# A change to a kernel

A Trainium2 kernel in raw Bass. Each change is traced through the code before it is run; then its result is given, and at the end why.

## The inputs

From the reference program:

~~~python
kernel_name = 'mk_dlrm_tower_d1_rec_r8_7ca2cd'
~~~

The reference program's inputs, by name, type and shape:

~~~text
dense_ctx: float32 [512, 16]
ids: int32 [512, 24]
tbl_0: float32 [1000, 16]
tbl_1: float32 [1000, 16]
tbl_2: float32 [1000, 16]
tbl_3: float32 [1000, 16]
tbl_4: float32 [125000, 16]
tbl_5: float32 [1250, 16]
tbl_6: float32 [1000, 16]
tbl_7: float32 [1000, 16]
tbl_8: float32 [1250, 16]
tbl_9: float32 [1250, 16]
tbl_10: float32 [1000, 16]
tbl_11: float32 [12500, 16]
tbl_12: float32 [12500, 16]
tbl_13: float32 [125000, 16]
tbl_14: float32 [1000, 16]
tbl_15: float32 [1000, 16]
tbl_16: float32 [12500, 16]
tbl_17: float32 [12500, 16]
tbl_18: float32 [1000, 16]
tbl_19: float32 [1000, 16]
tbl_20: float32 [125000, 16]
tbl_21: float32 [12500, 16]
tbl_22: float32 [1250, 16]
tbl_23: float32 [125000, 16]
W_top1: float32 [208, 512]
b_top1: float32 [512]
W_top2: float32 [512, 256]
b_top2: float32 [256]
W_top3: float32 [256, 1]
L0_rec_W0: float32 [576, 64]
L0_rec_W1: float32 [1536, 64]
L0_rec_W2: float32 [1536, 64]
~~~

## The kernel

This version passes the check below.

~~~python
from contextlib import ExitStack
import numpy as np
import concourse.bass as bass
from concourse import mybir
B, F, D = 512, 24, 16
H = 64
SMALL = 4
SIZES = [16] * SMALL + [32] * 14
UNITS = len(SIZES)
STARTS = [sum(SIZES[:u]) for u in range(UNITS)]
LAST = UNITS - 1
SWITCH = 5
WARM = 10
FIRST_STORES = 3
EARLY_STORES = {3: 5, 4: 6, 5: 7, 6: 8}
LATE_STORES = {0: 3, 1: 4, 6: 9, 7: 10, 8: 11, 9: 12, 10: 13, 11: 14, 12: 15, 13: 16, 14: 17}
UB = max(SIZES)
NS = UB // 2 * D
NU = 2 * NS
U, V, I, J = 8, 16, 3, 4
ROW = UB * I * D
BO = 16
BY_V, BY_U = I + 1, I
COLS = B * F // 128
AXB, RXB, X0B = 4, 3, 4
GB = 8
FH = F // 2
GC = (FH + 1) * GB
M1, M2 = 512, 256
Q1, Q2 = M1 // 128, M2 // 128
BODY = STARTS[LAST]
def dlrm_tower(nc, table, ids, dense_t, w0a, w0b, w1, w2, wt1, bt1, wt2, bt2, wt3,
               sel, eye, mask, x0_rows, out):
    f32, i32 = mybir.dt.float32, mybir.dt.int32
    ALU, ACT, AX = mybir.AluOpType, mybir.ActivationFunctionType, mybir.AxisListType
    def products(u, i):
        return I * u + i + 1
    def landed(u, buffers, transfers):
        return 16 * transfers * (u // buffers + 1)
    with ExitStack() as ctx:
        def sb(name, shape, dt=f32):
            return ctx.enter_context(nc.sbuf_tensor(name, shape, dt))
        def psum(name, shape):
            return ctx.enter_context(nc.psum_tensor(name, shape, f32))
        def sem(name):
            return ctx.enter_context(nc.semaphore(name))
        ids_sb = sb("ids_sb", [128, 2, COLS], i32)
        idx_sb = sb("idx_sb", [128, COLS], i32)
        w0a_sb = sb("w0a_sb", [128, I, H])
        w0b_sb = sb("w0b_sb", [128, I, H])
        w0_sb = sb("w0_sb", [128, I, H])
        w1_sb = sb("w1_sb", [128, I, J, H])
        w2_sb = sb("w2_sb", [128, FH, H])
        wt1a_sb = sb("wt1a_sb", [128, M1])
        wt1b_sb = sb("wt1b_sb", [H + D, M1])
        wt2_sb = sb("wt2_sb", [128, Q1, M2])
        wt3_sb = sb("wt3_sb", [128, Q2])
        bt1_sb = sb("bt1_sb", [128, Q1])
        bt2_sb = sb("bt2_sb", [128, Q2])
        sel_sb = sb("sel_sb", [128, 2, 128])
        eye_sb = sb("eye_sb", [128, 128])
        mask_sb = sb("mask_sb", [128, GB])
        emb = sb("emb", [128, COLS, D])
        ax = sb("ax", [128, AXB, ROW])
        rx = sb("rx", [128, RXB, ROW])
        x0i = sb("x0i", [F * UB // GB, X0B, GB * D])
        z1 = sb("z1", [128, 2, I, NU])
        x1_sb = sb("x1_sb", [128, 2, NS])
        z2 = sb("z2", [128, 2, I, J * NU])
        x2_sb = sb("x2_sb", [128, NS])
        x2t = sb("x2t", [128, 2, 128])
        bd = sb("bd", [128, 2, 4, 2, FH + 1, GB])
        g_sb = sb("g_sb", [128, FH + 1, B])
        s1 = sb("s1", [128, B // 2])
        in_a = sb("in_a", [128, B])
        in_b = sb("in_b", [H + D, B])
        h1 = z2[:, 0, 0].rearrange("p (q b) -> p q b", q=Q1)
        h2 = z2[:, 0, 1, 0:Q2 * B].rearrange("p (q b) -> p q b", q=Q2)
        y_sb = sb("y_sb", [1, B])
        ring = psum("ring", [128, 4, 512])
        x1_ps = psum("x1_ps", [128, 512])
        x2_ps = psum("x2_ps", [128, 512])
        ps6 = psum("ps6", [128, 512])
        ps7 = psum("ps7", [128, 512])
        ids_in, mask_in, w0_in, consts_in, w1_in, w_in = (
            sem("ids_in"), sem("mask_in"), sem("w0_in"), sem("consts_in"), sem("w1_in"), sem("w_in"))
        idx_ready = sem("idx_ready")
        gathered = [sem("gathered_%d" % u) for u in range(UNITS)]
        stored = [sem("stored_%d" % u) for u in range(UNITS)]
        ax_in = [sem("ax_in_%d" % b) for b in range(AXB)]
        rx_in = [sem("rx_in_%d" % b) for b in range(RXB)]
        x0i_in = [sem("x0i_in_%d" % b) for b in range(X0B)]
        w0_ready = sem("w0_ready")
        z1_done, l1_done, x1_copied, s1_done = sem("z1_done"), sem("l1_done"), sem("x1_copied"), sem("s1_done")
        rep_done, z2_done, l2_done, x2_copied = sem("rep_done"), sem("z2_done"), sem("l2_done"), sem("x2_copied")
        x0_turned, x2_turned, x2t_copied, bd_done = (
            sem("x0_turned"), sem("x2_turned"), sem("x2t_copied"), sem("bd_done"))
        g_done, g_copied = sem("g_done"), sem("g_copied")
        in_ready_v = sem("in_ready_v")
        z3_done, z3_ready_v, z3_ready_a = sem("z3_done"), sem("z3_ready_v"), sem("z3_ready_a")
        h1_done, h1_ready_v, h1_ready_a = sem("h1_done"), sem("h1_ready_v"), sem("h1_ready_a")
        h2_done, h2_ready_v, h2_ready_a = sem("h2_done"), sem("h2_ready_v"), sem("h2_ready_a")
        y_done, y_ready, y_out = sem("y_done"), sem("y_ready"), sem("y_out")
        block = ctx.enter_context(nc.Block())
        def rows_of(u):
            m = SIZES[u] * D
            return x0_rows[u][0:F * m].rearrange("(f m) -> f m", m=m)
        def store(eng, u):
            n = SIZES[u]
            nb = n // BO
            eng.wait_ge(gathered[u], 16 * I * nb)
            first = STARTS[u] * F // 128
            src = emb[:, first:first + I * nb].rearrange("p (i b) d -> p i (b d)", i=I)
            dst = x0_rows[u][0:F * n * D].rearrange("(i p x) -> p i x", i=I, x=nb * D)
            eng.dma_start(dst, src).then_inc(stored[u], 16)
        @block.sync
        def _(sp):
            def load(u):
                m = SIZES[u] * D
                rows = rows_of(u)
                def by_v(i, first, end):
                    row = 8 * i + first if 8 * i + first < F else 0
                    src = rows[row:row + end - first].rearrange("v (a n) -> v a n", a=1)
                    sp.dma_start(rx[first * U:end * U, u % RXB, i * m:(i + 1) * m],
                                 src.to_broadcast([end - first, U, m])).then_inc(rx_in[u % RXB], 16)
                def by_u(i):
                    src = rows[i * U:(i + 1) * U].rearrange("(a u) n -> a u n", a=1)
                    sp.dma_start(ax[:, u % AXB, i * m:(i + 1) * m],
                                 src.to_broadcast([V, U, m])).then_inc(ax_in[u % AXB], 16)
                sp.wait_ge(stored[u], 16)
                if u >= RXB:
                    sp.wait_ge(z1_done, u - RXB + 1)
                by_v(0, 0, V)
                by_v(1, 0, V)
                by_v(2, 0, U)
                by_v(2, U, V)
                if u >= AXB:
                    sp.wait_ge(z2_done, products(u - AXB, I - 1))
                for i in range(I):
                    by_u(i)
                if u >= X0B:
                    sp.wait_ge(x0_turned, u - X0B + 1)
                k = F * SIZES[u] // GB
                sp.dma_start(x0i[0:k, u % X0B], rows.rearrange("f (q n) -> (f q) n", n=GB * D))\
                    .then_inc(x0i_in[u % X0B], 16)
            sp.dma_start(ids_sb[:], ids).then_inc(ids_in, 16)
            sp.dma_start(w0a_sb[:], w0a).then_inc(w0_in, 16)
            sp.dma_start(w0b_sb[:], w0b).then_inc(w0_in, 16)
            sp.dma_start(mask_sb[:], mask).then_inc(mask_in, 16)
            sp.dma_start(sel_sb[:], sel).then_inc(consts_in, 16)
            sp.dma_start(eye_sb[:], eye).then_inc(consts_in, 16)
            sp.dma_start(w1_sb[:], w1).then_inc(w1_in, 16)
            for u in range(UNITS):
                load(u)
            for dst, src in ((w2_sb, w2), (wt1a_sb, wt1[0:128]), (wt1b_sb, wt1[128:2 * H + H + D]),
                             (wt2_sb, wt2), (wt3_sb, wt3), (bt1_sb, bt1), (bt2_sb, bt2)):
                sp.dma_start(dst[:], src).then_inc(w_in, 16)
            sp.dma_start(in_b[H:H + D], dense_t).then_inc(w_in, 16)
            sp.wait_ge(y_ready, 2)
            sp.dma_start(out, y_sb[:]).then_inc(y_out, 16)
            sp.wait_ge(y_out, 16)
        @block.gpsimd
        def _(pool):
            pool.wait_ge(idx_ready, 1)
            for u in range(UNITS):
                first = STARTS[u] * F // 128
                for g in range(first, first + I * SIZES[u] // 16):
                    nc.gpsimd.indirect_dma_start(
                        out=emb[:, g, :], out_offset=None, in_=table[:, :],
                        in_offset=bass.IndirectOffsetOnAxis(ap=idx_sb[:, g:g + 1], axis=0),
                    ).then_inc(gathered[u], 16)
        @block.vector
        def _(dve):
            def layer1(u):
                n = SIZES[u]
                m = n * I * D
                dve.wait_ge(rx_in[u % RXB], landed(u, RXB, BY_V))
                dve.wait_ge(ax_in[u % AXB], landed(u, AXB, BY_U))
                if u >= 2:
                    dve.wait_ge(l1_done, u - 1)
                nc.vector.tensor_tensor(z1[:, u % 2, :, 0:n * D],
                                        ax[:, u % AXB, 0:m].rearrange("p (i x) -> p i x", i=I),
                                        rx[:, u % RXB, 0:m].rearrange("p (i x) -> p i x", i=I),
                                        ALU.mult).then_inc(z1_done, 1)
            def layer2(u, i):
                n = SIZES[u]
                if i == 0:
                    dve.wait_ge(rep_done, u + 1)
                    if u >= 2:
                        dve.wait_ge(l2_done, u - 1)
                left = ax[:, u % AXB, i * n * D:(i + 1) * n * D].rearrange("p (a s x) -> p a s x", a=1, s=2)
                left = left.to_broadcast([128, J, 2, n // 2 * D])
                right = ring[:].rearrange("p (s h) (j n) -> p (h j) s n", s=2, j=2)
                nc.vector.tensor_tensor(
                    z2[:, u % 2, i, 0:J * n * D].rearrange("p (j s n) -> p j s n", j=J, s=2),
                    right[:, :, :, 0:n // 2 * D], left, ALU.mult).then_inc(z2_done, 1)
            def s1_by_sample(first, end):
                n = SIZES[first]
                at = slice(STARTS[first], STARTS[end - 1] + n)
                half = slice(at.start // 2, at.stop // 2)
                for s in range(2):
                    cp = nc.vector.tensor_copy(
                        in_a[0:H, at].rearrange("p (u s b) -> p u s b", s=2, b=n // 2)[:, :, s],
                        s1[s * H:(s + 1) * H, half].rearrange("p (u b) -> p u b", b=n // 2))
                return cp
            dve.wait_ge(ids_in, 16)
            nc.vector.tensor_tensor(idx_sb[:], ids_sb[:, 0], ids_sb[:, 1], ALU.add).then_inc(idx_ready, 1)
            dve.wait_ge(w0_in, 32)
            nc.vector.tensor_tensor(w0_sb[:], w0a_sb[:], w0b_sb[:], ALU.add).then_inc(w0_ready, 1)
            layer1(0)
            for u in range(UNITS):
                n = SIZES[u]
                layer2(u, 0)
                layer2(u, 1)
                if u <= SWITCH:
                    layer1(u + 1)
                if u == LAST:
                    dve.wait_ge(s1_done, LAST)
                    s1_by_sample(0, SMALL)
                    s1_by_sample(SMALL, LAST)
                layer2(u, 2)
                if SWITCH <= u < LAST - 1:
                    layer1(u + 2)
                dve.wait_ge(x1_copied, u + 1)
                nc.vector.reduce_sum(s1[:, STARTS[u] // 2:(STARTS[u] + n) // 2],
                                     x1_sb[:, u % 2, 0:n // 2 * D].rearrange("p (b d) -> p b d", d=D), AX.X)\
                    .then_inc(s1_done, 1)
            for first, end, units in ((0, BODY, LAST), (BODY, B, UNITS)):
                dve.wait_ge(g_copied, units)
                nc.vector.tensor_copy(in_a[H:2 * H, first:end], g_sb[H:2 * H, FH, first:end]).then_inc(in_ready_v, 1)
                if first == 0:
                    dve.wait_ge(s1_done, UNITS)
                    s1_by_sample(LAST, UNITS)
            dve.wait_ge(z3_done, 1)
            nc.vector.tensor_copy(in_b[0:H, B // 2:B], x2_ps[H:2 * H, 0:B // 2]).then_inc(z3_ready_v, 1)
            for q in range(1, Q1, 2):
                dve.wait_ge(h1_done, q + 1)
                nc.vector.tensor_scalar(h1[:, q], ring[:, q], bt1_sb[:, q:q + 1], 0.0,
                                        ALU.add, ALU.max).then_inc(h1_ready_v, 1)
            dve.wait_ge(h2_done, 2)
            for c in range(2):
                at = slice(c * B // 2, (c + 1) * B // 2)
                nc.vector.tensor_scalar(h2[:, 1, at], x2_ps[:, at], bt2_sb[:, 1:2], 0.0, ALU.add, ALU.max)\
                    .then_inc(h2_ready_v, 1)
            for c, bank in enumerate((ps6, ps7)):
                dve.wait_ge(y_done, c + 1)
                nc.vector.tensor_copy(y_sb[:, c * B // 2:(c + 1) * B // 2], bank[c * H:c * H + 1, 0:B // 2])\
                    .then_inc(y_ready, 1)
        @block.tensor
        def _(pe):
            def main1(u):
                ns = SIZES[u] // 2 * D
                pe.wait_ge(z1_done, u + 1)
                if u >= 1:
                    pe.wait_ge(x1_copied, u)
                for i in range(I):
                    for s in range(2):
                        mm = nc.tensor.matmul(x1_ps[s * H:(s + 1) * H, 0:ns], w0_sb[:, i],
                                              z1[:, u % 2, i, s * ns:(s + 1) * ns], start=(i == 0), stop=(i == I - 1))
                mm.then_inc(l1_done, 1)
            def replicate(u):
                ns = SIZES[u] // 2 * D
                pe.wait_ge(x1_copied, u + 1)
                if u >= 1:
                    pe.wait_ge(z2_done, products(u - 1, I - 1))
                for jj in range(2):
                    for t in range(4):
                        at = slice(t * 32, (t + 1) * 32)
                        mm = nc.tensor.matmul(ring[:, t, jj * NS:jj * NS + ns], sel_sb[at, jj], x1_sb[at, u % 2, 0:ns],
                                              start=True, stop=True)
                mm.then_inc(rep_done, 1)
            def main2(u, i):
                ns = SIZES[u] // 2 * D
                if i == 0 and u >= 1:
                    pe.wait_ge(x2_copied, u)
                pe.wait_ge(z2_done, products(u, i))
                for j in range(J):
                    for s in range(2):
                        at = slice((2 * j + s) * ns, (2 * j + s + 1) * ns)
                        mm = nc.tensor.matmul(x2_ps[s * H:(s + 1) * H, 0:ns], w1_sb[:, i, j], z2[:, u % 2, i, at],
                                              start=(i == 0 and j == 0), stop=(i == I - 1 and j == J - 1))
                if i == I - 1:
                    mm.then_inc(l2_done, 1)
            def x0_by_column(u):
                k = F * SIZES[u] // GB
                pe.wait_ge(x0i_in[u % X0B], landed(u, X0B, 1))
                if u >= 1:
                    pe.wait_ge(bd_done, u)
                nc.tensor.transpose(ps7[:, 4 * GC:4 * GC + k], x0i[0:k, u % X0B], eye_sb[0:k, 0:k])\
                    .then_inc(x0_turned, 1)
            def x2_by_column(u):
                pe.wait_ge(x2_copied, u + 1)
                if u >= 1:
                    pe.wait_ge(x2t_copied, u)
                for g in range(SIZES[u] // 16):
                    tp = nc.tensor.transpose(ps6[:, g * 128:(g + 1) * 128],
                                             x2_sb[:, g * 128:(g + 1) * 128], eye_sb[:])
                tp.then_inc(x2_turned, 1)
            def outer_sums(u):
                groups = SIZES[u] // 16
                pe.wait_ge(bd_done, min(u + 2, UNITS))
                pe.wait_ge(x2t_copied, u + 1)
                if u >= 1:
                    pe.wait_ge(g_copied, u)
                for s in range(2):
                    for g in range(groups):
                        q = s * groups + g
                        for c in range(2):
                            mm = nc.tensor.matmul(ps7[c * H:(c + 1) * H, q * GC:(q + 1) * GC],
                                                  x2t[:, g, s * H:(s + 1) * H],
                                                  bd[:, u % 2, q, c].rearrange("p k b -> p (k b)"),
                                                  start=True, stop=True)
                mm.then_inc(g_done, 1)
            def mlp_in_a(q, first, end):
                nc.tensor.matmul(ring[:, q, first:end], wt1a_sb[:, q * 128:(q + 1) * 128],
                                 in_a[:, first:end], start=(first == 0), stop=False)
            pe.wait_ge(consts_in, 32)
            pe.wait_ge(w0_ready, 1)
            pe.wait_ge(stored[0], 16)
            for k in range(WARM):
                nc.tensor.matmul(ring[:, k % 4, 0:256], eye_sb[:], sel_sb[:].rearrange("p j n -> p (j n)"),
                                 start=True, stop=True)
            main1(0)
            replicate(0)
            pe.wait_ge(w1_in, 16)
            for u in range(UNITS):
                if u >= 1:
                    main2(u - 1, 2)
                if u >= 2:
                    outer_sums(u - 2)
                x0_by_column(u)
                if SWITCH < u < LAST:
                    main1(u + 1)
                main2(u, 0)
                if u >= 1:
                    x2_by_column(u - 1)
                main2(u, 1)
                if u <= SWITCH:
                    main1(u + 1)
                if u < LAST:
                    replicate(u + 1)
            outer_sums(LAST - 1)
            main2(LAST, 2)
            pe.wait_ge(w_in, 16 * 8)
            pe.wait_ge(in_ready_v, 1)
            mlp_in_a(0, 0, BODY)
            mlp_in_a(1, 0, BODY)
            x2_by_column(LAST)
            mlp_in_a(2, 0, BODY)
            outer_sums(LAST)
            mlp_in_a(3, 0, BODY)
            pe.wait_ge(g_copied, UNITS)
            for k in range(FH):
                for c, bank in enumerate((x1_ps, x2_ps)):
                    mm = nc.tensor.matmul(bank[c * H:(c + 1) * H, 0:B // 2], w2_sb[:, k],
                                          g_sb[:, k, c * B // 2:(c + 1) * B // 2],
                                          start=(k == 0), stop=(k == FH - 1))
            mm.then_inc(z3_done, 1)
            pe.wait_ge(in_ready_v, 2)
            for q in range(Q1):
                mlp_in_a(q, BODY, B)
            pe.wait_ge(z3_ready_a, 1)
            pe.wait_ge(z3_ready_v, 1)
            for q in range(Q1):
                nc.tensor.matmul(ring[:, q], wt1b_sb[:, q * 128:(q + 1) * 128], in_b[:], start=False, stop=True)\
                    .then_inc(h1_done, 1)
            for m, bank in enumerate((x1_ps, x2_ps)):
                for q in range(Q1):
                    if m == 0:
                        pe.wait_ge((h1_ready_a, h1_ready_v)[q % 2], q // 2 + 1)
                    mm = nc.tensor.matmul(bank[:], wt2_sb[:, q, m * 128:(m + 1) * 128], h1[:, q],
                                          start=(q == 0), stop=(q == Q1 - 1))
                mm.then_inc(h2_done, 1)
            pe.wait_ge(h2_ready_a, 1)
            for c, bank in enumerate((ps6, ps7)):
                nc.tensor.matmul(bank[c * H:c * H + 1, 0:B // 2], wt3_sb[:, 0:1], h2[:, 0, c * B // 2:(c + 1) * B // 2],
                                 start=True, stop=False)
            for c, bank in enumerate((ps6, ps7)):
                pe.wait_ge(h2_ready_v, c + 1)
                nc.tensor.matmul(bank[c * H:c * H + 1, 0:B // 2], wt3_sb[:, 1:2], h2[:, 1, c * B // 2:(c + 1) * B // 2],
                                 start=False, stop=True).then_inc(y_done, 1)
        @block.scalar
        def _(act):
            def copy(dst, src):
                return nc.scalar.activation(dst, src, ACT.Copy)
            def x1_copy(u):
                ns = SIZES[u] // 2 * D
                act.wait_ge(l1_done, u + 1)
                if u >= 2:
                    act.wait_ge(rep_done, u - 1)
                    act.wait_ge(s1_done, u - 1)
                copy(x1_sb[:, u % 2, 0:ns], x1_ps[:, 0:ns]).then_inc(x1_copied, 1)
            def x2_copy(u):
                ns = SIZES[u] // 2 * D
                act.wait_ge(l2_done, u + 1)
                if u >= 1:
                    act.wait_ge(x2_turned, u)
                copy(x2_sb[:, 0:ns], x2_ps[:, 0:ns]).then_inc(x2_copied, 1)
            def x2t_copy(u):
                act.wait_ge(x2_turned, u + 1)
                if u >= 1:
                    act.wait_ge(g_done, u)
                m = SIZES[u] // 16 * 128
                copy(x2t[:].rearrange("p g c -> p (g c)")[:, 0:m], ps6[:, 0:m]).then_inc(x2t_copied, 1)
            def bd_build(u):
                q = SIZES[u] // GB
                act.wait_ge(x0_turned, u + 1)
                if u >= 2:
                    act.wait_ge(g_done, u - 1)
                src = ps7[:, 4 * GC:4 * GC + F * q].rearrange("p (c k q) -> p q c k", c=2, q=q)
                for b in range(GB):
                    cp = nc.scalar.activation(bd[:, u % 2, 0:q, :, 0:FH, b], src, ACT.Copy, scale=mask_sb[:, b:b + 1])
                cp.then_inc(bd_done, 1)
            def g_copy(u):
                q = SIZES[u] // GB
                act.wait_ge(g_done, u + 1)
                act.wait_ge(x0_turned, min(u + 3, UNITS))
                copy(g_sb[:, :, STARTS[u]:STARTS[u] + SIZES[u]].rearrange("p k (q b) -> p q k b", b=GB),
                     ps7[:, 0:q * GC].rearrange("p (q k b) -> p q k b", q=q, b=GB)).then_inc(g_copied, 1)
            act.wait_ge(mask_in, 16)
            copy(bd[:, :, :, :, FH, :].rearrange("p a q c b -> p (a q c) b"),
                 mask_sb[:].rearrange("p (a b) -> p a b", a=1).to_broadcast([128, 16, GB]))
            for u in range(FIRST_STORES):
                store(act, u)
            x1_copy(0)
            for u in range(UNITS):
                if u >= 1:
                    x2_copy(u - 1)
                if u >= 2:
                    g_copy(u - 2)
                if u in EARLY_STORES:
                    store(act, EARLY_STORES[u])
                if SWITCH < u < LAST:
                    x1_copy(u + 1)
                bd_build(u)
                if u >= 1:
                    x2t_copy(u - 1)
                if u in LATE_STORES:
                    store(act, LATE_STORES[u])
                if u <= SWITCH:
                    x1_copy(u + 1)
            g_copy(LAST - 1)
            x2_copy(LAST)
            x2t_copy(LAST)
            g_copy(LAST)
            act.wait_ge(z3_done, 1)
            copy(in_b[0:H, 0:B // 2], x1_ps[0:H, 0:B // 2]).then_inc(z3_ready_a, 1)
            act.wait_ge(w_in, 16 * 8)
            for q in range(0, Q1, 2):
                act.wait_ge(h1_done, q + 1)
                nc.scalar.activation(h1[:, q], ring[:, q], ACT.Relu, bias=bt1_sb[:, q:q + 1])\
                    .then_inc(h1_ready_a, 1)
            act.wait_ge(h2_done, 1)
            nc.scalar.activation(h2[:, 0], x1_ps[:], ACT.Relu, bias=bt2_sb[:, 0:1]).then_inc(h2_ready_a, 1)
def kernel(**inputs):
    import concourse.bacc as _bacc
    from concourse.bass_utils import run_bass_kernel_spmd as _run
    x = {k: np.asarray(v) for k, v in inputs.items()}
    tables = [x[f"tbl_{f}"] for f in range(F)]
    starts = np.cumsum([0] + [t.shape[0] for t in tables[:-1]]).astype(np.int32)
    ids_g = np.zeros((128, 2, COLS), np.int32)
    for u, n in enumerate(SIZES):
        nb = n // BO
        rows = x["ids"][STARTS[u]:STARTS[u] + n].reshape(BO, nb, I, U)
        first = STARTS[u] * F // 128
        ids_g[:, 0, first:first + I * nb] = rows.transpose(3, 0, 2, 1).reshape(128, I * nb)
        field_starts = np.broadcast_to(starts.reshape(I, U).T[:, None, :, None], (U, BO, I, nb))
        ids_g[:, 1, first:first + I * nb] = field_starts.reshape(128, I * nb)
    w0 = x["L0_rec_W0"].reshape(F, F, H)
    w0a = np.zeros((V, U, I, H), w0.dtype)
    w0b = np.zeros((V, U, I, H), w0.dtype)
    for v in range(V):
        for u in range(U):
            for i in range(I):
                f, h = 8 * i + u, 8 * ((i + v // 8) % I) + v % 8
                w0a[v, u, i] = w0[f, h]
                if v >= 8:
                    w0b[v, u, i] = w0[h, f]
    w1 = x["L0_rec_W1"].reshape(I, U, J, V, H).transpose(3, 1, 0, 2, 4).reshape(128, I, J, H)
    w2 = x["L0_rec_W2"].reshape(2, FH, H, H).transpose(0, 2, 1, 3).reshape(128, FH, H)
    sel = np.zeros((4, 2, V, 2, V, U), np.float32)
    for v in range(V):
        for j in range(2):
            sel[:, j, v, j, v, :] = 1
    mask = np.zeros((128, GB), np.float32)
    for p in range(128):
        mask[p, p // D] = 1
    arrays = {
        "table": np.concatenate(tables, axis=0),
        "ids": ids_g,
        "dense_t": x["dense_ctx"].T,
        "w0a": w0a.reshape(128, I, H), "w0b": w0b.reshape(128, I, H), "w1": w1, "w2": w2,
        "wt1": x["W_top1"], "bt1": x["b_top1"].reshape(Q1, 128).T,
        "wt2": x["W_top2"].reshape(Q1, 128, M2).transpose(1, 0, 2), "bt2": x["b_top2"].reshape(Q2, 128).T,
        "wt3": x["W_top3"].reshape(Q2, 128).T,
        "sel": sel.reshape(128, 2, 128), "eye": np.eye(128, dtype=np.float32), "mask": mask,
    }
    arrays = {k: np.ascontiguousarray(v) for k, v in arrays.items()}
    nc = _bacc.Bacc("TRN2", target_bir_lowering=False, num_devices=1)
    aps = {k: nc.dram_tensor(k, v.shape, mybir.dt.from_np(v.dtype), kind="ExternalInput").ap()
           for k, v in arrays.items()}
    out = nc.dram_tensor("y", (B, 1), mybir.dt.float32, kind="ExternalOutput").ap()
    x0_rows = nc.dram_tensor("x0_rows", (UNITS, F * UB * D), mybir.dt.float32).ap()
    dlrm_tower(nc, x0_rows=x0_rows, out=out.rearrange("b o -> o b"), **aps)
    r = _run(nc, [arrays], core_ids=[0])
    return r.results[0]["y"]
~~~

## The check

Each version is built for the chip and then run in the instruction-level simulator with its race detector on. The run must end, and the outputs must be finite and agree with the reference within bounds. A version can fail by a data race, a semaphore race, a deadlock, NaN or inf, wrong values, a read of memory that it has not written, or a refusal by the build. The simulator fills memory that was never written with NaN and refuses most reads of bytes that still belong to an earlier tile.

## Change 1, to the kernel above

~~~diff
--- before.py
+++ after.py
@@ -4,23 +4,22 @@
 from concourse import mybir
 B, F, D = 512, 24, 16
 H = 64
-SMALL = 4
-SIZES = [16] * SMALL + [32] * 14
+SMALL = 6
+SIZES = [16] * SMALL + [32] * 13
 UNITS = len(SIZES)
 STARTS = [sum(SIZES[:u]) for u in range(UNITS)]
 LAST = UNITS - 1
-SWITCH = 5
+SWITCH = 7
 WARM = 10
 FIRST_STORES = 3
-EARLY_STORES = {3: 5, 4: 6, 5: 7, 6: 8}
-LATE_STORES = {0: 3, 1: 4, 6: 9, 7: 10, 8: 11, 9: 12, 10: 13, 11: 14, 12: 15, 13: 16, 14: 17}
+EARLY_STORES = {0: 3, 1: 4, 3: 6, 4: 7, 7: 10, 8: 11, 9: 12}
+LATE_STORES = {1: 5, 5: 8, 6: 9, 9: 13, 10: 14, 11: 15, 12: 16, 13: 17, 14: 18}
 UB = max(SIZES)
 NS = UB // 2 * D
 NU = 2 * NS
 U, V, I, J = 8, 16, 3, 4
 ROW = UB * I * D
 BO = 16
-BY_V, BY_U = I + 1, I
 COLS = B * F // 128
 AXB, RXB, X0B = 4, 3, 4
 GB = 8
@@ -104,36 +103,34 @@
         block = ctx.enter_context(nc.Block())
         def rows_of(u):
             m = SIZES[u] * D
-            return x0_rows[u][0:F * m].rearrange("(f m) -> f m", m=m)
+            return x0_rows[u][0:(F + U) * m].rearrange("(f m) -> f m", m=m)
         def store(eng, u):
             n = SIZES[u]
             nb = n // BO
             eng.wait_ge(gathered[u], 16 * I * nb)
             first = STARTS[u] * F // 128
             src = emb[:, first:first + I * nb].rearrange("p (i b) d -> p i (b d)", i=I)
-            dst = x0_rows[u][0:F * n * D].rearrange("(i p x) -> p i x", i=I, x=nb * D)
-            eng.dma_start(dst, src).then_inc(stored[u], 16)
+            dst = x0_rows[u][0:(F + U) * n * D].rearrange("(i p x) -> p i x", i=I + 1, x=nb * D)
+            eng.dma_start(dst[:, 0:I], src).then_inc(stored[u], 16)
+            eng.dma_start(dst[:, I], src[:, 0]).then_inc(stored[u], 16)
         @block.sync
         def _(sp):
             def load(u):
                 m = SIZES[u] * D
                 rows = rows_of(u)
-                def by_v(i, first, end):
-                    row = 8 * i + first if 8 * i + first < F else 0
-                    src = rows[row:row + end - first].rearrange("v (a n) -> v a n", a=1)
-                    sp.dma_start(rx[first * U:end * U, u % RXB, i * m:(i + 1) * m],
-                                 src.to_broadcast([end - first, U, m])).then_inc(rx_in[u % RXB], 16)
+                def by_v(i):
+                    src = rows[i * U:i * U + V].rearrange("v (a n) -> v a n", a=1)
+                    sp.dma_start(rx[:, u % RXB, i * m:(i + 1) * m],
+                                 src.to_broadcast([V, U, m])).then_inc(rx_in[u % RXB], 16)
                 def by_u(i):
                     src = rows[i * U:(i + 1) * U].rearrange("(a u) n -> a u n", a=1)
                     sp.dma_start(ax[:, u % AXB, i * m:(i + 1) * m],
                                  src.to_broadcast([V, U, m])).then_inc(ax_in[u % AXB], 16)
-                sp.wait_ge(stored[u], 16)
+                sp.wait_ge(stored[u], 32)
                 if u >= RXB:
                     sp.wait_ge(z1_done, u - RXB + 1)
-                by_v(0, 0, V)
-                by_v(1, 0, V)
-                by_v(2, 0, U)
-                by_v(2, U, V)
+                for i in range(I):
+                    by_v(i)
                 if u >= AXB:
                     sp.wait_ge(z2_done, products(u - AXB, I - 1))
                 for i in range(I):
@@ -141,7 +138,7 @@
                 if u >= X0B:
                     sp.wait_ge(x0_turned, u - X0B + 1)
                 k = F * SIZES[u] // GB
-                sp.dma_start(x0i[0:k, u % X0B], rows.rearrange("f (q n) -> (f q) n", n=GB * D))\
+                sp.dma_start(x0i[0:k, u % X0B], rows[0:F].rearrange("f (q n) -> (f q) n", n=GB * D))\
                     .then_inc(x0i_in[u % X0B], 16)
             sp.dma_start(ids_sb[:], ids).then_inc(ids_in, 16)
             sp.dma_start(w0a_sb[:], w0a).then_inc(w0_in, 16)
@@ -174,8 +171,8 @@
             def layer1(u):
                 n = SIZES[u]
                 m = n * I * D
-                dve.wait_ge(rx_in[u % RXB], landed(u, RXB, BY_V))
-                dve.wait_ge(ax_in[u % AXB], landed(u, AXB, BY_U))
+                dve.wait_ge(rx_in[u % RXB], landed(u, RXB, I))
+                dve.wait_ge(ax_in[u % AXB], landed(u, AXB, I))
                 if u >= 2:
                     dve.wait_ge(l1_done, u - 1)
                 nc.vector.tensor_tensor(z1[:, u % 2, :, 0:n * D],
@@ -286,6 +283,8 @@
                 pe.wait_ge(x0i_in[u % X0B], landed(u, X0B, 1))
                 if u >= 1:
                     pe.wait_ge(bd_done, u)
+                if u >= 2:
+                    pe.wait_ge(g_copied, u - 1)
                 nc.tensor.transpose(ps7[:, 4 * GC:4 * GC + k], x0i[0:k, u % X0B], eye_sb[0:k, 0:k])\
                     .then_inc(x0_turned, 1)
             def x2_by_column(u):
@@ -326,18 +325,21 @@
             for u in range(UNITS):
                 if u >= 1:
                     main2(u - 1, 2)
-                if u >= 2:
-                    outer_sums(u - 2)
-                x0_by_column(u)
                 if SWITCH < u < LAST:
                     main1(u + 1)
                 main2(u, 0)
-                if u >= 1:
+                if u >= 2:
+                    outer_sums(u - 2)
+                if u == LAST:
                     x2_by_column(u - 1)
+                    x0_by_column(u)
                 main2(u, 1)
                 if u <= SWITCH:
                     main1(u + 1)
                 if u < LAST:
+                    if u >= 1:
+                        x2_by_column(u - 1)
+                    x0_by_column(u)
                     replicate(u + 1)
             outer_sums(LAST - 1)
             main2(LAST, 2)
@@ -414,7 +416,6 @@
             def g_copy(u):
                 q = SIZES[u] // GB
                 act.wait_ge(g_done, u + 1)
-                act.wait_ge(x0_turned, min(u + 3, UNITS))
                 copy(g_sb[:, :, STARTS[u]:STARTS[u] + SIZES[u]].rearrange("p k (q b) -> p q k b", b=GB),
                      ps7[:, 0:q * GC].rearrange("p (q k b) -> p q k b", q=q, b=GB)).then_inc(g_copied, 1)
             act.wait_ge(mask_in, 16)
@@ -426,19 +427,19 @@
             for u in range(UNITS):
                 if u >= 1:
                     x2_copy(u - 1)
-                if u >= 2:
-                    g_copy(u - 2)
                 if u in EARLY_STORES:
                     store(act, EARLY_STORES[u])
                 if SWITCH < u < LAST:
                     x1_copy(u + 1)
-                bd_build(u)
+                if u >= 2:
+                    g_copy(u - 2)
+                if u <= SWITCH:
+                    x1_copy(u + 1)
                 if u >= 1:
                     x2t_copy(u - 1)
                 if u in LATE_STORES:
                     store(act, LATE_STORES[u])
-                if u <= SWITCH:
-                    x1_copy(u + 1)
+                bd_build(u)
             g_copy(LAST - 1)
             x2_copy(LAST)
             x2t_copy(LAST)
@@ -500,7 +501,7 @@
     aps = {k: nc.dram_tensor(k, v.shape, mybir.dt.from_np(v.dtype), kind="ExternalInput").ap()
            for k, v in arrays.items()}
     out = nc.dram_tensor("y", (B, 1), mybir.dt.float32, kind="ExternalOutput").ap()
-    x0_rows = nc.dram_tensor("x0_rows", (UNITS, F * UB * D), mybir.dt.float32).ap()
+    x0_rows = nc.dram_tensor("x0_rows", (UNITS, (F + U) * UB * D), mybir.dt.float32).ap()
     dlrm_tower(nc, x0_rows=x0_rows, out=out.rearrange("b o -> o b"), **aps)
     r = _run(nc, [arrays], core_ids=[0])
     return r.results[0]["y"]
~~~

### Trace

1. The diff, in order.
- Sizes: SMALL 4→6, with 13 units of 32. SWITCH is 7, the store tables are new and BY_V/BY_U are gone.
- `rows_of`/`store`: DRAM rows go from F to F+U. Two DMAs now increment `stored[u]`.
- `by_v`: three transfers per unit into `rx`, counted on `rx_in`.
- `sp.wait_ge(stored[u], 32)`; `x0i` reads `rows[0:F]`.
- `layer1`: both landed counts use I.
- `x0_by_column`: gains a `g_copied` wait (bank ps7).
- PE loop: outer_sums, x2_by_column and x0_by_column move.
- `g_copy`: loses its `x0_turned` wait.
- ACT loop: g_copy, x1_copy and bd_build are reordered.
- `x0_rows` is enlarged.

2. Sizes. 6·16 + 13·32 = 512, UNITS = 19, LAST = 18, BODY = 480. A small unit starts at column STARTS·24/128, that is 0, 3, 6 and so on, whole numbers. `s1_by_sample(0, 6)` covers samples 0..96 with b=8; `s1_by_sample(6, 18)` covers 96..480, twelve units of 32. Only two semaphores are added (one gathered, one stored), about 90 in all against the 256 on the core, of which some are reserved. SBUF tensors do not change.

3. Store tables. FIRST_STORES gives 0, 1, 2. By ACT trip: 0:3, 1:4 then 5, 3:6, 4:7, 5:8, 6:9, 7:10, 8:11, 9:12 then 13, 10:14, up to 14:18. Every unit appears once, in the increasing order SP loads them. x1_copy(8), on trip 7, needs unit 8, stored on trip 5; x1_copy(10), on trip 9, needs unit 10, stored on trip 7. The gathers wait only on `idx_ready`, so a store cannot wait on later ACT work.

4. Shapes of the new store. For n=32, nb=2: `(F + U) * n * D` = 16384 = 4·128·32, so p=128. `dst[:, 0:I]` is [128,3,32], like `src`. `dst[:, I]` is [128,32], like `src[:, 0]`. Region 3 is rows 24..31, holding fields 0..7. `by_v(2)` reads rows 16..31, so v≥8 gets fields 0..7, as the removed `by_v(2, U, V)` did with row 0. The host's `(i + v // 8) % I` matches. The row of `x0_rows` holds 32·32·16 = 16384 elements, enough. `rows[0:F]` gives k=96 rows of 128 for x0i, or 48 for a small unit.

5. Are the rx counts right? Three DMAs make 48 per use, and `landed(u, RXB, I)` = 48·(u//3+1). A slot's next round is issued after `z1_done >= u - 2`, so after the earlier wait was passed. Every such wait is for the full sum outstanding.

6. PE and ACT order, u=0 and 1. PE trip 0: main2(0,0), main2(0,1), main1(1), x0_by_column(0), replicate(1). ACT trip 0: store 3, x1_copy(1), bd_build(0), which waits `x0_turned >= 1`. PE reaches that transpose after main1(1), which needs `x1_copied >= 1` from x1_copy(0). No circle. Trip 1: x2_by_column(0) needs x2_copy(0), which needs l2_done from main2(0,2), first in the PE trip.

7. Middle trip u=9 (past SWITCH). PE: main2(8,2), main1(10), main2(9,0), outer_sums(7), main2(9,1), x2_by_column(8), x0_by_column(9), replicate(10). main1(10) needs z1 of unit 10, made in DVE trip 8 after layer2(8,2). outer_sums(7) needs bd_done 9 (bd_build(8), ACT trip 8), x2t_copied 8 (also trip 8) and g_copied 7. x0_by_column(9) needs g_copied 8, from ACT trip 9's g_copy(7), which needs only outer_sums(7), already passed. ACT's x1_copy(10) precedes it and needs main1(10), also passed. Loading unit 10 needs z1_done 8, z2 of unit 6 and the earlier x0i frees, all older. This order advances.

8. Last trip u=18. x2_by_column(17), then x0_by_column(18) waiting g_copied 17 (g_copy(16), after outer_sums(16)). bd_build(18) follows, so outer_sums(17)'s `min(19, 19)` can be met. g_copy(17) then frees outer_sums(18). DVE's `g_copied` 18 and 19 follow in turn.

9. Bank ps7: does the lost `x0_turned` wait in g_copy let ACT read while PE transposes? The Trainium skill's PSUM page says two engines may not touch one bank and quadrant together. After outer_sums(u-2) the next PE write of ps7 is x0_by_column(u), held by `pe.wait_ge(g_copied, u - 1)`. After the transpose the next write is outer_sums(u-1), held by bd_done u+1. For u=0 and 1 no outer sum has run. After outer_sums(17), outer_sums(18) waits g_copied 18. Both directions hold.

10. Single buffers. `x2t`: x2t_copy(u-1) waits g_done u-1, the last reader. `x2_sb`: x2_copy(u-1) waits x2_turned u-1. `bd[u%2]`: bd_build(u) waits g_done u-1, the reader two units back. ps6: x2_by_column waits x2t_copied.

11. Who else waits on `stored`? SP was raised to 32. Outside the hunks PE still has `pe.wait_ge(stored[0], 16)` before the WARM matmuls. Unit 0 now has two ACT DMAs, each `.then_inc(stored[u], 16)`, with no wait between them. Which one meets 16?

12. The Trainium skill's DMA page says a DMA's 16 comes from engines that finish independently, that completion is not FIFO per issuing engine, and that with two DMAs in flight on one semaphore a wait for the first 16 can pass on the second's completions. The 16 can therefore be the first store, the second, or a mixture, and later increments up to 32 are unordered with PE's wait. Every other DMA wait asks for the full outstanding total (w0_in 32, consts_in 32, w_in 128, gathered 16·I·nb); this is the sole partial one.

13. Does it harm data? PE's warm matmuls read only eye and sel, covered by consts_in, and SP's loads wait for 32. Values stay right; the fault is in the semaphore itself, which the check tests separately.

14. Weighing. Order, PSUM and shapes close. The remaining fault is the stale threshold on `stored[0]`, met early, at unit 0, and present on every schedule because both DMAs are issued back to back. The forecast is a semaphore race, with some chance that the detector ignores a wait which guards no data.

Verdict before the run: it fails with a semaphore race (chance of passing: 20 in 100).

### Result

The version failed with a semaphore race.

~~~text
SemaphoreRace: PE (I-800) waits for semaphore $126 stored_0 >= 16, which can be met by Activation (I-2074) (incremented it to 16) and also by Activation (I-2075) (incremented it to 32): on hardware the wait may pass after either.
~~~

## Trying a fix

Steps 11 and 12 found it. The PE wait of the message, `stored_0 >= 16`, is the line before the WARM matmuls; Activation I-2074 and I-2075 are the two DMAs of `store(act, 0)`, which take the count to 16 and 32. The wait has to ask for 32, as SP's does.

~~~diff
--- before.py
+++ after.py
@@ -316,5 +316,5 @@
             pe.wait_ge(consts_in, 32)
             pe.wait_ge(w0_ready, 1)
-            pe.wait_ge(stored[0], 16)
+            pe.wait_ge(stored[0], 32)
             for k in range(WARM):
                 nc.tensor.matmul(ring[:, k % 4, 0:256], eye_sb[:], sel_sb[:].rearrange("p j n -> p (j n)"),
~~~

With 32 the PE wait counts both increments of `stored[0]`, and nothing increments that semaphore again, so no other event can meet it. Both stores are issued on ACT before `x1_copy(0)`, so the longer wait closes no circle. SP already asks for 32 on every unit. The remaining risk is a fault that this early stop hid, in the reordered use of ps7 or in the new store tables; steps 3 and 7 to 10 argue against one. Chance of passing: 85 in 100.

The patched version passed the check.

The pass confirms that `pe.wait_ge(stored[0], 32)` clears the reported race and the check finds no second fault behind it; the patched version was not run on a chip. The patch cures the fault, since 32 is reached only when both stores have landed. It gives up only an earlier start of the warm-up, and no part of the change. The printed lines show no other wait on `stored` that asks for less than 32. The new orders passed together, so none is proven alone.

## Why change 1 failed

A wait for a count races with an increment that it did not count when that increment can meet the wait in the place of those counted and is ordered neither after the wait nor after those counted. The message states the rule for this pair, and the Trainium skill's DMA page gives the ground. Before the change one DMA made the whole count, which protected the same line.

A chip would at most start the warm-up at another moment (not run); only the checker objects.

The trace in hindsight. The forecast was right. Step 11 decided it by finding the wait outside the hunks, and step 12 counted the two increments against it. Step 12's "this is the sole partial one" holds as it is worded, against the outstanding total: `landed(u, RXB, I)` = 48·(u//3+1) can be less than the final total of its semaphore, but by step 5 the next round of a slot is issued only after that wait has passed, while here a second DMA can already be in flight when 16 is asked for. The doubt in step 14, whether a wait guarding no data is reported, is settled by the message: it is. The patched version differs only in this wait, so its pass agrees with the orders closed in steps 6 to 9.

To carry over. When a change makes several DMAs increment a semaphore that one DMA used to complete, find every wait on that semaphore, on all engines and outside the changed hunks, and check that it asks for the full sum in flight, unless every increment that it leaves out is ordered after the wait or after the increments that it counts.
